# A change to a kernel

A Trainium2 kernel in raw Bass. Each change is traced through the code before it is run; then its result is given, and at the end why.

## The inputs

From the reference program:

~~~python
kernel_name = 'mk_macaron_d1_jaxref_r8_05fe4f'
~~~

The reference program's inputs, by name, type and shape:

~~~text
L0_attn_x: float32 [8, 512, 128]
L0_attn_Wq: float32 [128, 128]
L0_attn_Wk: float32 [128, 64]
L0_attn_Wv: float32 [128, 64]
L0_attn_Wo: float32 [128, 128]
L0_attn_head_scales: float32 [8]
L0_attn_head_dirs: float32 [8, 3]
L0_ffn_gate_w: float32 [16, 128]
L0_ffn_w1: float32 [16, 128, 512]
L0_ffn_w2: float32 [16, 512, 128]
~~~

## The kernel

This version passes the check below. Parts that the changes do not touch are left out, as marked.

~~~python
from contextlib import ExitStack
import numpy as np
import concourse.bass as bass
from concourse import mybir
F32 = mybir.dt.float32
BF16 = mybir.dt.bfloat16
I32 = mybir.dt.int32
ALU = mybir.AluOpType
ACT = mybir.ActivationFunctionType
X = mybir.AxisListType.X
P = 128
B, T, D = 8, 512, 128
TOKENS = B * T
TILES = TOKENS // P
TB = T // P
H, KV, HD = 8, 4, 16
G = H // KV
# ... lines 18 to 35 left out
def constants():
# ... lines 37 to 39 left out
    def add(name, a):
# ... lines 41 to 43 left out
    add("ident", np.eye(P))
# ... lines 45 to 48 left out
    add("cos", np.concatenate([cos, cos], -1))
    add("sin", np.concatenate([-sin, sin], -1))
    add("descend", np.broadcast_to(E - np.arange(E), (P, E)))
    add("base", np.broadcast_to(np.arange(E) * CAP - 1, (P, E)))
    add("token", np.arange(TB)[None, :] * P + p[:, None])
    add("nhalf", np.full((P, TB), -0.5))
# ... lines 55 to 57 left out
    add("own_head", np.broadcast_to(own_head, (P, G, KV, 2, HD)))
    add("repeat", (np.arange(H * SINKS)[None, :] % SINKS) == row)
# ... lines 60 to 63 left out
    addh("identb", np.eye(P))
# ... lines 65 to 87 left out
class Count:
# ... lines 89 to 95 left out
    def value(self):
        at = self.base + self.local
        return at if self.turn is None else self.turn * self.per + at
# ... lines 99 to 101 left out
class Bank:
    def __init__(self):
        self.last = None
    def take(self, eng, i, sem, reads, wait=lambda eng, s, value: eng.wait_ge(s, value)):
        if self.last is not None:
            s, value, at = self.last
            v = value(at if isinstance(at, int) == isinstance(i, int) else i - 1)
            if not isinstance(v, int) or v > 0:
                wait(eng, s, v)
        self.last = (sem, reads, i)
    def drain(self, eng, i):
        s, value, at = self.last
        eng.wait_ge(s, value(at if isinstance(at, int) else i - 1))
def macaron(nc, x, Wq, Wk, Wv, Wo, head_scales, head_dirs, gate_w, w1, w2, out):
# ... lines 116 to 131 left out
    with ctx:
        def sb(name, shape, dt=F32):
            return ctx.enter_context(nc.sbuf_tensor(name, shape, dt))
        def sem(name):
            return ctx.enter_context(nc.semaphore(name))
        cft = sb("cft", [P, cf.shape[1]])
        cht = sb("cht", [P, ch.shape[1]], BF16)
        tab = {k: cft[:, a:b] for k, (a, b) in at.items()}
        tab16 = {k: cht[:, a:b] for k, (a, b) in ath.items()}
        ident, identb = tab["ident"], tab16["identb"]
# ... lines 142 to 148 left out
        dirs = sb("dirs", [P, H, 3])
        hs4 = sb("hs4", [P, H])
# ... lines 151 to 193 left out
        roped = sb("roped", [P, TB, H + KV, HD])
        rtmp = sb("rtmp", [P, TB, H + KV, HD])
        dprod = sb("dprod", [P, TB, H, 3])
        dsum = sb("dsum", [P, TB, H])
        dscaled = sb("dscaled", [P, TB, H])
        part1 = sb("part1", [P, TB, H + KV, HD], BF16)
        part2 = sb("part2", [P, TB, H + KV, HD], BF16)
        rest = sb("rest", [P, TB, H + KV, HD])
# ... lines 202 to 218 left out
        on = sb("on", [P, D])
        oT = sb("oT", [P, P])
        sc = [ctx.enter_context(nc.psum_tensor(f"sc{i}", [P, 2, 512], F32)) for i in range(2)]
        b4, b5, b6, b7 = (ctx.enter_context(nc.psum_tensor(f"b{i}", [P, 512], F32)) for i in (4, 5, 6, 7))
        hid = [sc[0][:, 0, 0:CAP], sc[0][:, 1, 0:CAP], sc[1][:, 0, 0:CAP], sc[1][:, 1, 0:CAP]]
# ... lines 224 to 274 left out
        a_qkv_copied = sem("a_qkv_copied")
        a_roped = sem("a_roped")
        a_bent = sem("a_bent")
# ... lines 278 to 307 left out
        def wait(eng, s, value):
            if not isinstance(value, int) or value > 0:
                eng.wait_ge(s, value)
        def wait_apart(eng, s, value):
            if isinstance(value, int):
# ... lines 313 to 315 left out
            eng.wait_ge(s, value)
        def has(i, n):
            return not isinstance(i, int) or 0 <= i < n
        def sweep(eng, step, start, lo, hi, stop, counts=()):
            for i in range(start, lo):
                step(i)
            with eng.Fori(lo, hi) as i:
                for c, per in counts:
                    c.enter(i - lo, per)
                step(i)
            for c, per in counts:
                c.leave(hi - lo)
            for i in range(hi, stop):
                step(i)
        def sweep2(eng, step, start, lo, hi, stop, counts=()):
            for i in range(start, lo):
                step(i, i // 2, i % 2)
            with eng.Fori(lo // 2, hi // 2) as j:
                for c, per in counts:
                    c.enter(j - lo // 2, per)
                for u in range(2):
                    step(j * 2 + u, j, u)
            for c, per in counts:
                c.leave((hi - lo) // 2)
            for i in range(hi, stop):
                step(i, i // 2, i % 2)
        R_LO, R_HI = 2, B - 2
        E_LO, E_HI = 1, PAIRS - 1
        E2_LO, E2_HI = 2, PAIRS - 2
        def last_batch(b):
            return isinstance(b, int) and b == B
        def tiles(n, k):
            return xall[:, bass.ds(n, k), :]
        def rotate(v, link, u):
            half, h = HD // 2, H + KV
            two = slice(2 * u, 2 * u + 2)
# ... lines 352 to 358 stand in the diff
            sp.dma_start(xall[:, 0:TB, :], x_b[0]).then_inc(x_in[0], 16)
            sp.dma_start(cft[:, :], cf_d).then_inc(tables_in, 16)
            sp.dma_start(gw[:, :], gate_w).then_inc(tables_in, 16)
            sp.dma_start(cht[:, :], ch_d).then_inc(tables_in, 16)
            sp.dma_start(fresh[:], fresh_d).then_inc(fresh_in, 16)
            sp.dma_start(xall[:, TB:2 * TB, :], x_b[1]).then_inc(x_in[1], 16)
            for b in range(2, B):
                if b == 4:
                    sp.wait_ge(fresh_in, 16)
                    for a in range(PAIRS):
                        sp.dma_start(slots_p[0][a], fresh[:]).then_inc(fresh_out[0], 16)
                sp.wait_ge(x_in[b % 2], 16 * (b // 2))
                sp.dma_start(xall[:, TB * b:TB * (b + 1), :], x_b[b]).then_inc(x_in[b % 2], 16)
            for i in range(2):
                sp.dma_start(w1s[i][:, :], w1[i]).then_inc(w1_in[i], 16)
                sp.dma_start(w2s[i][:], w2_e[i]).then_inc(w2_in[i], 16)
            sp.dma_start(wqkv[:, 0:D], Wq).then_inc(weights_in, 16)
            sp.dma_start(wqkv[:, D:D + KV * HD], Wk).then_inc(weights_in, 16)
            sp.dma_start(wqkv[:, D + KV * HD:2 * D], Wv).then_inc(weights_in, 16)
            sp.dma_start(wo[:, :], Wo).then_inc(weights_in, 16)
            sp.dma_start(dirs[:].rearrange("p h c -> p (h c)"),
                         head_dirs.rearrange("h c -> (h c)").unsqueeze(0).to_broadcast([P, H * 3])).then_inc(weights_in, 16)
            sp.dma_start(hs4[:, :], head_scales.unsqueeze(0).to_broadcast([P, H])).then_inc(weights_in, 16)
            sp.dma_start(kT[KR:KR + MR].rearrange("r k t p -> r k (t p)"), ones_d).then_inc(weights_in, 16)
            def experts(phase):
                g0 = PAIRS * phase
                for s in range(2):
                    sp.wait_ge(scattered[s], 16 * TB * 4 * (1 + phase))
                sp.wait_ge(fresh_out[phase], 16 * PAIRS)
                sp.dma_start(rows[:, 0], slots_p[phase][0]).then_inc(rows_in, 16)
                if phase == 0:
                    sp.dma_start(x1_d, x_rows).then_inc(x_copied, 16)
                def step(p):
                    g = p + g0
                    first_pair, last_pair = isinstance(p, int) and p == 0, isinstance(p, int) and p == PAIRS - 1
                    if not last_pair:
                        sp.wait_ge(rows_in, (g + 1) * 16)
                        sp.dma_start(rows[:, bass.ds(p + 1, 1)], slots_p[phase][bass.ds(p + 1, 1)].rearrange("a p c w -> p a c w")).then_inc(rows_in, 16)
                    if not first_pair:
                        sp.wait_ge(e_yps[1], g)
                        sp.dma_start(w2s[1][:], w2_e[bass.ds(p * 2 + 1, 1)].rearrange("e p c d -> (e p) c d")).then_inc(w2_in[1], 16)
                    if last_pair and phase == 1:
                        return
                    nxt = 0 if last_pair else p * 2 + 2
                    sp.wait_ge(e_hid, (g * 2 + 1) * FC)
                    sp.dma_start(w1s[0][:, :], w1[bass.ds(nxt, 1)].rearrange("e p f -> (e p) f")).then_inc(w1_in[0], 16)
                    sp.wait_ge(e_hid, (g * 2 + 2) * FC)
                    sp.dma_start(w1s[1][:, :], w1[bass.ds(nxt + 1, 1)].rearrange("e p f -> (e p) f")).then_inc(w1_in[1], 16)
                    sp.wait_ge(e_yps[0], g + 1)
                    sp.dma_start(w2s[0][:], w2_e[bass.ds(nxt, 1)].rearrange("e p c d -> (e p) c d")).then_inc(w2_in[0], 16)
                sweep(sp, step, 0, E_LO, E_HI, PAIRS)
                if phase == 0:
                    sp.wait_ge(e_yps[1], PAIRS)
                    sp.dma_start(w2s[1][:], w2_e[1]).then_inc(w2_in[1], 16)
            experts(0)
            sp.wait_ge(x_copied, 16)
            for u in range(2):
                sp.wait_ge(e_scattered[u], 16 * PC * PAIRS // 2)
            for b in range(B):
                wait(sp, x1_in, 16 * b)
                sp.dma_start(xall[:, TB * b:TB * (b + 1), :], x1_b[b]).then_inc(x1_in, 16)
            for a in range(PAIRS):
                sp.dma_start(slots_p[1][a], fresh[:]).then_inc(fresh_out[1], 16)
            for b in range(B):
                sp.wait_ge(x_added, TB * (b + 1))
                sp.dma_start(out_b[b], xall[:, TB * b:TB * (b + 1), :]).then_inc(out_written, 16)
            experts(1)
            for u in range(2):
                sp.wait_ge(e_scattered[u], 16 * PC * PAIRS)
        @block.tensor
# ... lines 429 to 437 stand in the diff
            def r_turn(g, i, g_of):
                bank4.take(pe, i, r_xnT, lambda i: g_of(i) + 1)
                for t in range(TB):
                    pe.wait_ge(r_xn, g * TB + (t + 1))
                    last = turn(b4[:, P * t:P * (t + 1)], xn[:, t, :], ident)
                last.then_inc(r_turned, 1)
            def r_logit(g, i, g_of, bank, ps):
                pe.wait_ge(r_xnT, g + 1)
                bank.take(pe, i, r_diff, lambda i: g_of(i) + 1)
                for t in range(TB):
                    last = mm(ps[:, E * t:E * (t + 1)], xnT[:, t, :], gwT[:, :], start=(t == 0), stop=(t == TB - 1), skip_group_check=True)
                last.then_inc(r_logits, 1)
            def r_ranks(g, i, g_of):
                pe.wait_ge(r_onehot, g + 1)
                bank7.take(pe, i, r_based, lambda i: g_of(i) + 1)
                mm(b7[:, 0:TB * E], tab16["upto"], onehot[:].rearrange("p t e -> p (t e)"), start=True, stop=False, skip_group_check=True)
                for t in range(TB):
                    last = mm(b7[:, E * (t + 1):E * (TB + 1)].rearrange("p (t e) -> p t e", e=E), tab16["ones"],
                              onehot[:, t:t + 1, :].to_broadcast([P, TB - t, E]), start=False, stop=(t == TB - 1), skip_group_check=True)
                last.then_inc(r_rank, 1)
            def route_step(k, j, u):
                if has(k + 1, B):
                    r_turn(k + 1, k, lambda i: i + 1)
                if has(k, B):
                    r_ranks(k, k, lambda i: i)
                if has(k + 1, B):
                    r_logit(k + 1, k, lambda i: i + 1, bank5, b5)
            sweep2(pe, route_step, -1, R_LO, R_HI, B)
            def experts(phase):
                g0 = PAIRS * phase
                def turn_in(p):
                    g = p + g0
                    wait(pe, e_rows, (max(g - 2, g0) if isinstance(p, int) else g - 2) * PC)
                    for c in range(PC):
                        pe.wait_ge(e_xn, g * PC + (c + 1))
                        last = turn(b4[:, P * c:P * (c + 1)] if c < 4 else b5[:, 0:P], en[:, c, :], ident)
                    last.then_inc(e_turned, 1)
                def up(p, a):
# ... lines 476 to 479 left out
                    for f in range(FC):
                        wait(pe, e_gelu, (g * 2 + a - 1) * FC + f + 1)
                        mm(hid[f], w1s[a][:, P * f:P * (f + 1)], enT[:, :, HALF * a:HALF * (a + 1)],
                           start=True, stop=True).then_inc(e_hid, 1)
                def down(p, a):
# ... lines 485 to 487 left out
                    for f in range(FC):
                        pe.wait_ge(e_gelu, (g * 2 + a) * FC + f + 1)
                        last = mm(yps[a], w2s[a][:, f, :], hT[a][:, f, :], start=(f == 0), stop=(f == FC - 1))
                    last.then_inc(e_yps[a], 1)
                def turn_back(p):
# ... lines 493 to 499 left out
                    for c in range(PC):
                        last = turn(b4[:, P * c:P * (c + 1)] if c < 4 else b5[:, 0:P], yT[:, c, :], ident)
                    last.then_inc(e_back, 1)
                def step(p):
# ... lines 504 to 509 left out
                    if has(p + 1, PAIRS):
                        turn_in(p + 1)
                        if isinstance(p, int) and p == -1:
                            warm(3)
                    elif has(p, PAIRS):
# ... lines 515 to 517 left out
                    if has(p - 1, PAIRS) and not (isinstance(p, int) and p == PAIRS - 1):
                        turn_back(p - 1)
                pe.wait_ge(scattered[1], 16 * TB * 4 * (1 + phase))
                warm(8)
# ... lines 522 to 534 left out
            warm(8)
            def a_turn(bb, b):
                bank6.take(pe, b, a_xnT, lambda b: b + 4)
                for t in range(TB):
                    pe.wait_ge(a_xn, bb * TB + (t + 1))
                    last = turn(b6[:, P * t:P * (t + 1)], an[:, t, :], ident)
                last.then_inc(a_turned, 1)
            def a_project(bb, b, half):
                pe.wait_ge(a_xnT, bb + 1)
                bank6.take(pe, b, a_qkv_copied, lambda b: (b + 2) * 2 + half + 1)
                for u in range(2):
                    last = mm(b6[:, 2 * D * u:2 * D * (u + 1)], anT[:, 2 * half + u, :], wqkv[:, :],
                              start=(u == 0), stop=(u == 1), skip_group_check=True)
                last.then_inc(a_qkv, 1)
            def turn_q(n, t, bb, b, d):
                pe.wait_ge(a_stacked, bb * 2 + (t // 2 + 1))
                bank4.take(pe, b, q_copied, lambda b: b * TB + d + 1)
                for h in range(H):
                    last = turn(b4h[0:KR, P * h:P * (h + 1)], qs[:, t, h, :], identb)
                last.then_inc(q_turned, 1)
            def turn_k(n, t, b, d):
                bank4.take(pe, b, k_copied, lambda b: b * TB + d + 1)
                for j in range(KV):
                    last = turn(b4h[0:KR, P * j:P * (j + 1)], ks[:, t, j, :], identb)
                last.then_inc(k_turned, 1)
            def scores(n, t):
                pe.wait_ge(k_copied, n + 1)
                lo = 0 if t else P
                for h in range(2):
                    wait(pe, st_exp, n * 2 + h - 3)
                    for jj in range(2):
                        j = 2 * h + jj
                        bank = sc[h][:, jj, :].rearrange("p (g k) -> p g k", g=G)
                        for g in range(G):
                            last = mm(bank[:, g, lo:2 * P], qT[0:KR, j, g, t, :],
# ... lines 570 to 572 left out
            def sink_scores(t, b):
                bank7.take(pe, b, ps_diff, lambda b: b * ST + t)
                cols = b7[:, 0:H * SINKS].rearrange("p (h s) -> p h s", s=SINKS)
                if t == 1:
                    mm(cols, identb, tab16["sink1"].unsqueeze(1).to_broadcast([P, H, SINKS]), start=True, stop=False, skip_group_check=True)
                for h in range(H):
                    last = mm(cols[:, h, :], qT[0:KR, h // G, h % G, t, :], kT[0:KR, h // G, 0, 0:SINKS],
                              start=(t > 1 and h == 0), stop=(h == H - 1), skip_group_check=True)
                last.then_inc(sink_ready, 1)
            def turned_scores(n, t, h, more):
# ... lines 583 to 585 left out
                for jj in range(2):
                    j = 2 * h + jj
                    bank = sc[h][:, jj, :].rearrange("p (b g q) -> p b g q", b=2, g=G)
                    lo = 0 if t else 1
                    mm(bank[:, lo:], identb, tab16["turned_window"].rearrange("p (b q) -> p b q", b=2)[:, lo:].unsqueeze(2).to_broadcast([P, 2 - lo, G, P]),
                       start=True, stop=False, skip_group_check=True)
                    for kb in range(lo, 2):
                        last = mm(bank[:, kb], kT[:, j, t - 1 + kb, :], qT[:, j, :, t, :], start=False, stop=(kb == 1), skip_group_check=True)
                last.then_inc(st_ready, 1)
            def turn_max(n, b, d):
                pe.wait_ge(nm_split, n + 1)
                bank6.take(pe, b, nm_copied, lambda b: b * TB + d + 1)
                for g in range(G):
                    last = turn(b6h[KR:KR + MR, P * g:P * (g + 1)], nm3[:, g].rearrange("p k c -> p (k c)"), identb)
                last.then_inc(nm_turned, 1)
            def turn_sinks(t, bb, b):
                pe.wait_ge(ps_exp, bb * ST + t)
                bank6.take(pe, b, ps_copied, lambda b: b * ST + t if t < ST else b * ST)
                turn(b6[0:H * SINKS, 0:P], psk[t % 2][:, :], ident).then_inc(ps_turned, 1)
            def sink_values(b):
                bank7.take(pe, b, a_vsink, lambda b: b + 1, wait_apart)
                pe.wait_ge(v_copied, b * TB + 1)
                mm(b7[0:H * SINKS, 0:P], tab["repeat"][0:SINKS, :],
                   vaug[0:SINKS, 0].rearrange("p j c -> p (j c)"), start=True, stop=True).then_inc(a_vs, 1)
            def values(n, t, h, bb):
# ... lines 611 to 613 left out
                pe.wait_ge(st_exp, n * 2 + h + 1)
                first = 0 if t else 1
                for kb in range(first, 2):
                    for j in (2 * h, 2 * h + 1):
                        last = mm(b5[2 * HD * j:2 * HD * (j + 1), 0:G * P], vaug[:, t - 1 + kb, j, :],
                                  probs[t % 2][:, j, kb].rearrange("p g q -> p (g q)"),
                                  start=(kb == first), stop=(t == 0 and kb == 1), skip_group_check=True)
                if h == 1:
                    if t:
                        pe.wait_ge(ps_copied, bb * ST + t)
                        pe.wait_ge(a_vsink, bb + 1)
                        for g in range(G):
                            last = mm(b5[:, P * g:P * (g + 1)], vsink[:, g, :], pskT[:, :], start=False, stop=(g == G - 1), skip_group_check=True)
                    last.then_inc(pv_ready, 1)
            def turn_sums(n, b, d):
                pe.wait_ge(u_copied, n + 1)
                bank6.take(pe, b, o_normed, lambda b: b * TB + d + 1)
                for g in range(G):
                    last = turn(b6[:, P * g:P * (g + 1)], ou[:, g, :], ident)
                last.then_inc(u_turned, 1)
            def turn_out(n, b, d):
                pe.wait_ge(o_normed, n + 1)
                bank4.take(pe, b, o_copied, lambda b: b * TB + d + 1)
                turn(b4[:, 0:P], on[:, :], ident).then_inc(o_turned, 1)
            def project(n, b, d):
                pe.wait_ge(o_copied, n + 1)
                bank7.take(pe, b, x_added, lambda b: b * TB + d + 1)
                mm(b7[:, 0:D], oT[:, :], wo[:, :], start=True, stop=True).then_inc(wo_ready, 1)
            def step(b):
                for t in range(TB):
                    k = b * TB + t
                    c, d, e, f = k + 1, k + 2, k - 1, k - 2
                    tc, td, te = (t + 1) % TB, (t + 2) % TB, (t - 1) % TB
                    be, bd = b + (t - 1) // TB, b + (t + 2) // TB
                    if t == 1 and has(b, B):
# ... lines 649 to 660 stand in the diff
                        turned_scores(k, t, 0, has(c, TILES))
                    if has(e, TILES):
# ... lines 663 to 668 stand in the diff
                        r_logit(b - 2 + B, b, lambda i: i - 2 + B, bank7, b7)
                    if t == (1 if last_batch(b) else 2) and has(b - 2, B):
# ... lines 671 to 676 stand in the diff
                        values(e, te, 1, be)
                    if t == 3 and has(b - 1, B):
                        r_turn(b - 1 + B, b, lambda i: i - 1 + B)
                    if has(f, TILES):
                        project(f, b, t - 2)
                    if t < 2 and has(b + 2, B):
                        a_project(b + 2, b, t)
                        if t == 1 and isinstance(b, int) and b == -2:
                            warm(5)
                    if t == 3 and has(b + 3, B):
                        a_turn(b + 3, b)
                        if isinstance(b, int) and b < -1:
                            warm(2 if b == -3 else 5)
            for b in range(-3, B + 2):
                step(b)
            pe.wait_ge(st_exp, 2 * TILES)
            pe.wait_ge(u_copied, TILES)
            bank4.drain(pe, 0)
            bank6.drain(pe, 0)
            bank7.drain(pe, 0)
            experts(1)
        @block.scalar
        def _(act):
            act.wait_ge(gw_turned, 1)
            nc.scalar.copy(gwT[:, :], b6[:, 0:E]).then_inc(gw_copied, 1)
            def normalise(n0, dst, r, nb, done, which=range(TB)):
                for t in which:
                    nc.scalar.activation(dst[:, t, :], tiles(n0 + t, 1).rearrange("p a d -> p (a d)"), ACT.Identity,
                                         scale=r[:, t:t + 1], bias=nb[:, t:t + 1]).then_inc(done, 1)
            def r_norm_wait(g):
                wait_apart(act, r_turned, g)
                wait_apart(act, r_shift, g + 1)
            def r_copy(g):
                act.wait_ge(r_turned, g + 1)
                wait(act, r_logits, g)
# ... lines 712 to 751 left out
            def a_norm_wait(bb):
                wait_apart(act, a_turned, bb)
                wait_apart(act, a_shift, bb + 1)
            def qkv_copy(bb, half):
                act.wait_ge(a_qkv, bb * 2 + half + 1)
                wait(act, a_roped, bb * 2)
                ps = b6[:, :].rearrange("p (u h d) -> p u h d", u=2, d=HD)
                nc.scalar.copy(qkv[:, 2 * half:2 * half + 2], ps[:, :, 0:H + KV])
                nc.scalar.copy(vall[:, bass.ds(bb * TB + 2 * half, 2)].rearrange("p u k d -> p u (k d)"),
                               b6[:, :].rearrange("p (u c) -> p u c", u=2)[:, :, D + KV * HD:]).then_inc(a_qkv_copied, 1)
            def step(b):
                for t in range(TB):
# ... lines 764 to 766 left out
                    if has(f, TILES):
                        act.wait_ge(pv_ready, f + 1)
                        wait(act, u_turned, f)
                        nc.scalar.copy(ou[:].rearrange("p g q -> p (g q)"), b5[:, 0:G * P]).then_inc(u_copied, 1)
# ... lines 771 to 778 left out
                    for h in range(2):
                        if has(k, TILES):
                            act.wait_ge(st_ready, k * 2 + h + 1)
                            wait(act, pv_ready, k - 1)
                            if t:
                                nc.scalar.activation(probs[t % 2][:, 2 * h:2 * h + 2].rearrange("p j b g q -> p j (b g q)"),
                                                     sc[h][:], ACT.Exp).then_inc(st_exp, 1)
                            else:
                                nc.scalar.activation(probs[0][:, 2 * h:2 * h + 2, 1].rearrange("p j g q -> p j (g q)"),
                                                     sc[h][:, :, G * P:2 * G * P], ACT.Exp).then_inc(st_exp, 1)
# ... lines 789 to 809 left out
                    if has(c, TILES):
                        act.wait_ge(nm_turned, c + 1)
                        nc.scalar.copy(qT[KR:KR + MR, :, :, tc, :].rearrange("r k g q -> r g k q"),
                                       b6h[KR:KR + MR, 0:G * P].rearrange("r (g q) -> r g q", g=G).unsqueeze(2).to_broadcast([MR, G, KV, P])).then_inc(nm_copied, 1)
# ... lines 814 to 833 left out
        def _(dve):
            v = nc.vector
            chain = Count(vec_chain)
            def link(ins, wait=wait):
                ins.then_inc(vec_chain, 1)
                wait(dve, vec_chain, chain.up())
            def mark(ins):
                ins.then_inc(vec_chain, 1)
# ... lines 842 to 845 left out
            def fresh_ranks():
                v.tensor_copy(base[:, :], tab["base"])
                link(v.tensor_copy(tok_now[:, :], tab["token"]))
            def means(n0, st, m, ve, done):
                for t in range(TB):
                    ins = v.bn_stats(st[:, t, :], tiles(n0 + t, 1).rearrange("p a d -> p (a d)"))
                link(ins, wait_apart)
                for t in range(TB):
                    ins = v.bn_aggr(m[:, t, :], st[:, t, :])
                link(ins)
                v.tensor_scalar(ve[:, :], m[:, :, 1], EPS, None, ALU.add).then_inc(done, 1)
            def shift(m, r, nb, done):
                v.scalar_tensor_tensor(nb[:, :], m[:, :, 0], -1.0, r[:, :], ALU.mult, ALU.mult).then_inc(done, 1)
# ... lines 859 to 862 left out
            def r_route(g, s, before, ps, norm=None):
                m, r = (mv[s], rstd[s]) if norm is None else norm
                logits = ps[:, 0:TB * E].rearrange("p (t e) -> p t e", e=E)
                dve.wait_ge(r_logits, g + 1)
                largest = mark(v.tensor_reduce(lmax[:, :], logits, X, ALU.max))
                need(largest)
                v.tensor_tensor(ldiff[:], logits, lmax[:, :].unsqueeze(2).to_broadcast([P, TB, E]), ALU.subtract).then_inc(r_diff, 1)
                dve.wait_ge(r_diff, g + 1)
                candidates = mark(v.scalar_tensor_tensor(cand[:], ldiff[:], 0.0, tab["descend"].unsqueeze(1).to_broadcast([P, TB, E]), ALU.is_equal, ALU.mult))
                need(candidates)
                chosen = mark(v.tensor_reduce(first[:, :], cand[:], X, ALU.max))
                need(chosen)
                v.tensor_tensor(onehot[:], cand[:], first[:, :].unsqueeze(2).to_broadcast([P, TB, E]), ALU.is_equal).then_inc(r_onehot, 1)
# ... lines 876 to 879 left out
                v.tensor_scalar(tok_now[:, :], tok_now[:, :], float(T), None, ALU.add)
            def r_place(g, s):
                dve.wait_ge(r_exp, g + 1)
                mark(v.tensor_reduce(lsum[:, :], lexp[:], X, ALU.add))
                dve.wait_ge(r_rank, g + 1)
                placed = mark(v.tensor_tensor(place[:], b7[:, 0:TB * E].rearrange("p (t e) -> p t e", e=E),
                                              base[:, :].unsqueeze(1).to_broadcast([P, TB, E]), ALU.add))
                v.tensor_scalar(limit[:, :], first[:, :], -float(CAP), float((E + 1) * CAP), ALU.mult, ALU.add)
                need(placed)
                own = mark(v.tensor_tensor(place[:], place[:], onehot[:], ALU.mult))
                v.tensor_tensor(base[:, :], b7[:, TB * E:(TB + 1) * E], base[:, :], ALU.add).then_inc(r_based, 1)
                doubled = mark(v.tensor_scalar(lsum[:, :], lsum[:, :], 2.0, None, ALU.mult))
                need(own)
                slotted = mark(v.tensor_reduce(slot[:, :], place[:], X, ALU.add))
# ... lines 894 to 896 left out
                link(v.tensor_tensor(valid[:, :], slot[:, :], limit[:, :], ALU.is_lt))
                link(v.scalar_tensor_tensor(slot[:, :], slot[:, :], NOWHERE, valid[:, :], ALU.subtract, ALU.mult))
                v.tensor_scalar(slot_i[s][:, :], slot[:, :], NOWHERE, None, ALU.add).then_inc(r_slots, 1)
            def route_step(k, j, u):
                if has(k + 1, B):
                    r_shift_of(k + 1, (u + 1) % 2)
                if has(k, B):
                    r_route(k, u, j * (16 * TB), b5)
# ... lines 905 to 911 left out
            def experts(phase):
                g0 = PAIRS * phase
                def norm(p):
# ... lines 915 to 917 left out
                    for c in range(PC):
                        r = rows[:, bass.ds(p, 1), c, :].rearrange("p a w -> p (a w)")
                        v.tensor_scalar(en[:, c, :], r[:, 0:D], r[:, MEAN:MEAN + 1], r[:, RSTD:RSTD + 1], ALU.subtract, ALU.mult).then_inc(e_xn, 1)
                def copy_in(p):
# ... lines 922 to 925 left out
                    v.tensor_copy(enT[:, 4, :], b5[:, 0:P]).then_inc(e_xT, 1)
                def add_back(p, u, before):
# ... lines 928 to 932 left out
                    for c in range(PC):
                        v.scalar_tensor_tensor(yrow[u][:, c, :], b4[:, P * c:P * (c + 1)] if c < 4 else b5[:, 0:P],
                                               r[:, c, WEIGHT:WEIGHT + 1], r[:, c, 0:D], ALU.mult, ALU.add).then_inc(e_rows, 1)
                def step(p, j, u):
                    if has(p + 1, PAIRS):
                        norm(p + 1)
                        copy_in(p + 1)
                    if has(p - 1, PAIRS):
                        add_back(p - 1, (u + 1) % 2, j + (u - 1) + g0 // 2)
                sweep2(dve, step, -1, E2_LO, E2_HI, PAIRS + 1)
            experts(0)
            dve.wait_ge(weights_in, 16 * N_WEIGHTS)
            v.tensor_scalar(wqkv[:, 0:D], wqkv[:, 0:D], SCALE, None, ALU.mult)
            v.tensor_scalar(hs4[:, :], hs4[:, :], 1.0 / SCALE, None, ALU.mult).then_inc(weights_scaled, 1)
            dve.wait_ge(weights_scaled, 1)
            fresh_ranks()
            def maxima(n, t, b):
                for h in range(2):
                    wait_apart(dve, s_ready, n * 2 + h + 1)
                    lo = 0 if t else P
                    for i in range(H // 2):
                        ins = v.tensor_tensor_reduce(junk[:, H // 2 * h + i, lo:], sc[h][:, i // G, 2 * P * (i % G) + lo:2 * P * (i % G + 1)], tab16["window"][:, lo:],
                                                     scale=1.0, scalar=MASKED, op0=ALU.add, op1=ALU.max, accum_out=mx[:, H // 2 * h + i:H // 2 * h + i + 1])
                    ins.then_inc(s_maxed, 1)
                sinks = b7[:, 0:H * SINKS].rearrange("p (h s) -> p h s", s=SINKS)
                if t:
                    dve.wait_ge(sink_ready, b * ST + t)
                    link(v.tensor_reduce(nsink[:, :], sinks, X, ALU.max, negate=True))
                    link(v.scalar_tensor_tensor(nm[:, :], mx[:, :], -1.0, nsink[:, :], ALU.mult, ALU.min))
                else:
                    dve.wait_ge(s_maxed, n * 2 + 2)
                    link(v.tensor_scalar(nm[:, :], mx[:, :], -1.0, None, ALU.mult))
                wait(dve, nm_turned, n)
                m3 = nm3[:].rearrange("p g k c -> p k g c")
                mg = nm[:, :].rearrange("p (k g) -> p k g", g=G)
                rg = nrest[:, :].rearrange("p (k g) -> p k g", g=G)
                link(v.tensor_copy(m3[:, :, :, 0], mg))
                link(v.tensor_tensor(rg, mg, m3[:, :, :, 0], ALU.subtract))
                link(v.tensor_copy(m3[:, :, :, 1], rg))
                v.tensor_tensor(m3[:, :, :, 2], rg, m3[:, :, :, 1], ALU.subtract).then_inc(nm_split, 1)
# ... lines 973 to 989 stand in the diff
                if half == 0:
# ... lines 991 to 998 stand in the diff
                    v.tensor_copy(q5[:, t, :, 3:5, :], part2[:, t, 0:H].unsqueeze(2).to_broadcast([P, H, 2, HD]))
                    v.tensor_copy(k5[:, t, :, 1:6:2, :], part1[:, t, H:].unsqueeze(2).to_broadcast([P, KV, 3, HD]))
                    ins = v.tensor_copy(k5[:, t, :, 0:5:4, :], part2[:, t, H:].unsqueeze(2).to_broadcast([P, KV, 2, HD]))
                ins.then_inc(a_stacked, 1)
            def add(n):
                dve.wait_ge(wo_ready, n + 1)
                xf = tiles(n, 1).rearrange("p a d -> p (a d)")
                v.tensor_tensor(xf, b7[:, 0:D], xf, ALU.add).then_inc(x_added, 1)
            def output(n):
                dve.wait_ge(u_turned, n + 1)
                o5 = b6[:, 0:G * P].rearrange("p (g j u d) -> p g j u d", g=G, u=2, d=HD)
                link(v.reciprocal(rden[:], o5[:, :, :, 1, 0]))
                wait(dve, o_turned, n)
                v.tensor_tensor(on[:, :].rearrange("p (j g d) -> p g j d", g=G, d=HD), o5[:, :, :, 0],
                                rden[:].unsqueeze(3).to_broadcast([P, G, KV, HD]), ALU.mult).then_inc(o_normed, 1)
            def step(b):
                for t in range(TB):
                    k = b * TB + t
                    c, f = k + 1, k - 2
                    if t == 1 and has(b, B):
                        dve.wait_ge(a_vs, b + 1)
                        wait(dve, pv_ready, b * TB)
                        v.tensor_tensor(vsink[:], b7[0:H * SINKS, 0:P].unsqueeze(1).to_broadcast([H * SINKS, G, P]),
                                        tab["own_head"][0:H * SINKS, :].rearrange("p (g c) -> p g c", g=G), ALU.mult).then_inc(a_vsink, 1)
                    if t == 2 and has(b + 3, B):
                        dve.wait_ge(a_rstd, b + 4)
                        shift(amv, arstd, anbias, a_shift)
                    if has(c, TILES):
                        maxima(c, (t + 1) % TB, b)
                    if has(f, TILES):
                        output(f)
# ... lines 1030 to 1036 stand in the diff
                    if t == 1:
                        if has(b + 3, B):
# ... lines 1039 to 1045 stand in the diff
                            r_place(b - 2 + B, b % 2)
                        if has(b - 1, B):
                            dve.wait_ge(x_added, b * TB)
                            dve.wait_ge(r_xn, (b - 1 + B) * TB)
                            means((b - 1) * TB, stats, mv[0], veps, r_var)
# ... lines 1051 to 1061 stand in the diff
                step(b)
            experts(1)
        @block.gpsimd
        def _(pool):
            gp = nc.gpsimd
            chain = Count(pool_chain)
            def link(ins):
                ins.then_inc(pool_chain, 1)
                pool.wait_ge(pool_chain, chain.up())
            gp.memset(vaug[:, :, :, HD:2 * HD], 1.0)
            pool.wait_ge(tables_in, 48)
            def rstds(g, ve, r, var, done):
                pool.wait_ge(var, g + 1)
                gp.tensor_tensor(r[:, :], ve[:, :], tab["nhalf"], ALU.pow).then_inc(done, 1)
            def scatter(g, s, phase, which=range(TB)):
                wait_apart(pool, r_slots, g + 1)
                wait_apart(pool, r_payx, g + 1)
                for t in which:
                    gp.indirect_dma_start(out=slots_d[phase], out_offset=bass.IndirectOffsetOnAxis(ap=slot_i[s][:, t:t + 1], axis=0),
                                          in_=pay[s][:, t, :], in_offset=None, bounds_check=E * CAP - 1, oob_is_err=False).then_inc(scattered[s], 16)
            def route_step(k, j, u):
                if has(k + 2, B):
                    rstds(k + 2, veps, rstd[u], r_var, r_rstd)
                if has(k, B):
                    if isinstance(k, int) and k == 0:
                        pool.wait_ge(fresh_out[0], 16 * PAIRS)
                    scatter(k, u, 0)
            sweep2(pool, route_step, -2, R_LO, R_HI, B)
            def experts(phase):
                g0 = PAIRS * phase
                to = out_rows if phase else x1_d
                def step(p, j, u):
                    for c in range(PC):
                        wait_apart(pool, e_rows, (p + g0) * PC + (c + 1))
                        gp.indirect_dma_start(out=to, out_offset=bass.IndirectOffsetOnAxis(ap=ytok[u][:, c:c + 1], axis=0),
                                              in_=yrow[u][:, c, :], in_offset=None, bounds_check=TOKENS - 1, oob_is_err=False).then_inc(e_scattered[u], 16)
                sweep2(pool, step, 0, E2_LO, E2_HI, PAIRS)
            pool.wait_ge(x_copied, 16)
# ... lines 1100 to 1108 stand in the diff
                    d = k + 2
                    if has(d, TILES):
                        pool.wait_ge(a_qkv_copied, (b + (t + 2) // TB) * 2 + 2)
                        wait(pool, pv_ready, k)
                        gp.tensor_copy(vaug[:, (t + 2) % TB, :, 0:HD], vall[:, bass.ds(d, 1)].rearrange("p a k d -> p (a k) d")).then_inc(v_copied, 1)
                    if t == 1 and has(b + 3, B):
                        rstds(b + 3, aveps, arstd, a_var, a_rstd)
                    if t == 1 and has(b + 2, B):
                        rope(b + 2)
                    if t < 3 and 0 <= b - 3 < B - 2:
                        scatter(b - 3 + B, (b - 1) % 2, 1, (t + 1,))
                    if t == 2 and last_batch(b):
                        scatter(b - 2 + B, 0, 1, (0,))
                    if t == 2 and has(b - 1, B):
                        rstds(b - 1 + B, veps, rstd[0], r_var, r_rstd)
                    if t == 3 and isinstance(b, int) and b == 1:
                        pool.wait_ge(fresh_out[1], 16 * PAIRS)
                    if t == 3 and has(b - 2, B):
                        scatter(b - 2 + B, b % 2, 1, (0,) if b < B else (1, 2, 3) if last_batch(b) else range(TB))
            for b in range(-3, B + 2):
                step(b)
            pool.wait_ge(out_written, 16 * B)
            experts(1)
ROUTE_LINKS = 12
_INS = ["L0_attn_x", "L0_attn_Wq", "L0_attn_Wk", "L0_attn_Wv", "L0_attn_Wo", "L0_attn_head_scales", "L0_attn_head_dirs",
        "L0_ffn_gate_w", "L0_ffn_w1", "L0_ffn_w2"]
def kernel(**inputs):
    import numpy as _np
    import concourse.bacc as _bacc
    from concourse import mybir as _mybir
    from concourse.bass_utils import run_bass_kernel_spmd as _run
    nc = _bacc.Bacc("TRN2", target_bir_lowering=False, num_devices=1)
    arrays, args = {}, []
    for name in _INS:
        a = _np.ascontiguousarray(inputs[name])
        arrays[f"in_{name}"] = a
# ... lines 1145 to 1149 left out
~~~

## The check

Each version is built for the chip and then run in the instruction-level simulator with its race detector on. The run must end, and the outputs must be finite and agree with the reference within bounds. A version can fail by a data race, a semaphore race, a deadlock, NaN or inf, wrong values, a read of memory that it has not written, or a refusal by the build. The simulator fills memory that was never written with NaN and refuses most reads of bytes that still belong to an earlier tile.

## Change 1, to the kernel above

~~~diff
--- before.py
+++ after.py
@@ -352,7 +352,7 @@
             v.tensor_tensor(roped[:, two], qkv[:, two], cos4[:, two].unsqueeze(2).to_broadcast([P, 2, h, HD]), ALU.mult)
             v.tensor_tensor(rtmp[:, two, :, 0:half], qkv[:, two, :, half:], sin4[:, two, 0:half].unsqueeze(2).to_broadcast([P, 2, h, half]), ALU.mult)
             link(v.tensor_tensor(rtmp[:, two, :, half:], qkv[:, two, :, 0:half], sin4[:, two, half:].unsqueeze(2).to_broadcast([P, 2, h, half]), ALU.mult))
-            v.tensor_tensor(roped[:, two], roped[:, two], rtmp[:, two], ALU.add).then_inc(a_roped, 1)
+            return v.tensor_tensor(roped[:, two], roped[:, two], rtmp[:, two], ALU.add)
         block = ctx.enter_context(nc.Block())
         @block.sync
         def _(sp):
@@ -429,9 +429,9 @@
         def _(pe):
             mm, turn = nc.tensor.matmul, nc.tensor.transpose
             bank4, bank5, bank6, bank7 = Bank(), Bank(), Bank(), Bank()
-            def warm(n):
+            def warm(n, into=sc[1][:, 1, :]):
                 for _ in range(n):
-                    mm(sc[1][:, 1, :], identb, cht[:, 0:512], start=True, stop=True)
+                    mm(into, identb, cht[:, 0:512], start=True, stop=True)
             pe.wait_ge(tables_in, 48)
             bank6.take(pe, 0, gw_copied, lambda i: 1)
             turn(b6[:, 0:E], gw[:, :], ident[0:E, 0:E]).then_inc(gw_turned, 1)
@@ -649,12 +649,16 @@
                         sink_values(b)
                     if has(c, TILES):
                         scores(c, tc)
+                        if c == 0:
+                            warm(2, b5[:, :])
                         if tc:
                             sink_scores(tc, b)
                     if has(e, TILES) and te:
                         turn_sinks(te, be, b)
                     if has(d, TILES):
                         turn_q(d, td, bd, b, t + 2)
+                        if d < 2:
+                            warm(4, b5[:, :])
                     if has(f, TILES):
                         turn_sums(f, b, t - 2)
                     if has(k, TILES):
@@ -663,6 +667,8 @@
                         values(e, te, 0, be)
                     if has(d, TILES):
                         turn_k(d, td, b, t + 2)
+                        if d < 2:
+                            warm(4, b5[:, :])
                     if has(k, TILES):
                         turned_scores(k, t, 1, has(c, TILES))
                     if t == 0 and has(b - 2, B):
@@ -671,6 +677,8 @@
                         r_ranks(b - 2 + B, b, lambda i: i - 2 + B)
                     if has(c, TILES):
                         turn_max(c, b, t + 1)
+                        if c < 2:
+                            warm(3, b5[:, :])
                     if has(f, TILES):
                         turn_out(f, b, t - 2)
                     if has(e, TILES):
@@ -973,17 +981,29 @@
                 if t:
                     wait(dve, ps_exp, b * ST + t - 1)
                     v.tensor_tensor(psd[:], sinks, nm[:, :].unsqueeze(2).to_broadcast([P, H, SINKS]), ALU.add).then_inc(ps_diff, 1)
-            def bend(bb):
-                dve.wait_ge(a_roped, bb * 2 + 2)
-                q3 = roped[:, :, 0:H, 0:3]
-                d4 = dirs[:].unsqueeze(1).to_broadcast([P, TB, H, 3])
-                link(v.tensor_tensor(dprod[:], q3, d4, ALU.mult))
-                link(v.tensor_reduce(dsum[:], dprod[:], X, ALU.add))
-                link(v.tensor_tensor(dscaled[:], dsum[:], hs4[:, :].unsqueeze(1).to_broadcast([P, TB, H]), ALU.mult))
-                link(v.tensor_tensor(dprod[:], dscaled[:].unsqueeze(3).to_broadcast([P, TB, H, 3]), d4, ALU.mult))
-                link(v.tensor_tensor(q3, q3, dprod[:], ALU.add))
-                link(v.tensor_copy(part1[:], roped[:]))
-                v.tensor_tensor(rest[:], roped[:], part1[:], ALU.subtract).then_inc(a_bent, 1)
+            def bend(bb, two=slice(0, TB)):
+                n = two.stop - two.start
+                q3 = roped[:, two, 0:H, 0:3]
+                d4 = dirs[:].unsqueeze(1).to_broadcast([P, n, H, 3])
+                link(v.tensor_tensor(dprod[:, two], q3, d4, ALU.mult))
+                link(v.tensor_reduce(dsum[:, two], dprod[:, two], X, ALU.add))
+                link(v.tensor_tensor(dscaled[:, two], dsum[:, two], hs4[:, :].unsqueeze(1).to_broadcast([P, n, H]), ALU.mult))
+                link(v.tensor_tensor(dprod[:, two], dscaled[:, two].unsqueeze(3).to_broadcast([P, n, H, 3]), d4, ALU.mult))
+                link(v.tensor_tensor(q3, q3, dprod[:, two], ALU.add))
+                link(v.tensor_copy(part1[:, two], roped[:, two]))
+                return v.tensor_tensor(rest[:, two], roped[:, two], part1[:, two], ALU.subtract)
+            def first_half():
+                dve.wait_ge(a_qkv_copied, 1)
+                link(rotate(v, link, 0))
+                link(bend(0, slice(0, 2)))
+                link(v.tensor_copy(part2[:, 0:2], rest[:, 0:2]))
+                stack_half(0, a_roped)
+            def second_half():
+                dve.wait_ge(a_roped, 2)
+                bend(0, slice(2, TB)).then_inc(a_bent, 1)
+                dve.wait_ge(a_bent, 1)
+                link(v.tensor_copy(part2[:, 2:TB], rest[:, 2:TB]))
+                stack_half(1)
             q5 = qs[:].rearrange("p t h (s d) -> p t h s d", s=NP)
             k5 = ks[:].rearrange("p t h (s d) -> p t h s d", s=NP)
             def stack(bb, half):
@@ -991,8 +1011,12 @@
                     dve.wait_ge(a_bent, bb + 1)
                     link(v.tensor_copy(part2[:], rest[:]))
                 wait(dve, k_turned, (bb - 1) * TB + 2 * half + 2)
+                stack_half(half)
+            def stack_half(half, half_read=None):
                 two = slice(2 * half, 2 * half + 2)
-                v.tensor_tensor(q5[:, two, :, 5, :], rest[:, two, 0:H], part2[:, two, 0:H], ALU.subtract)
+                ins = v.tensor_tensor(q5[:, two, :, 5, :], rest[:, two, 0:H], part2[:, two, 0:H], ALU.subtract)
+                if half_read is not None:
+                    ins.then_inc(half_read, 1)
                 v.tensor_tensor(k5[:, two, :, 2, :], rest[:, two, H:], part2[:, two, H:], ALU.subtract)
                 for t in (2 * half, 2 * half + 1):
                     v.tensor_copy(q5[:, t, :, 0:3, :], part1[:, t, 0:H].unsqueeze(2).to_broadcast([P, H, 3, HD]))
@@ -1030,7 +1054,7 @@
                     if t == 1 and last_batch(b):
                         r_place(b - 2 + B, b % 2)
                     if t == 0:
-                        if has(b + 1, B):
+                        if has(b + 1, B) and b + 1:
                             stack(b + 1, 0)
                         if has(b - 2, B):
                             r_route(b - 2 + B, b % 2, 16 * TB * (4 + (b - 2) // 2), b7, (mv[0], rstd[0]))
@@ -1039,7 +1063,7 @@
                             dve.wait_ge(x1_in, (b + 4) * 16)
                             wait(dve, a_xn, (b + 3) * TB)
                             means((b + 3) * TB, astats, amv, aveps, a_var)
-                        if has(b + 1, B):
+                        if has(b + 1, B) and b + 1:
                             stack(b + 1, 1)
                     if t == 2:
                         if has(b - 2, B) and not last_batch(b):
@@ -1051,11 +1075,12 @@
                     if t == 3:
                         if has(b - 1, B):
                             r_shift_of(b - 1 + B, 0)
-                        if isinstance(b, int) and b == -2:
-                            dve.wait_ge(a_qkv_copied, 2)
-                            rotate(v, link, 1)
-                        if has(b + 2, B):
-                            bend(b + 2)
+                        if b == -2:
+                            first_half()
+                            second_half()
+                        elif has(b + 2, B):
+                            dve.wait_ge(a_roped, (b + 2) * 2 + 2)
+                            bend(b + 2).then_inc(a_bent, 1)
                     if has(f, TILES):
                         add(f)
             for b in range(-3, B + 2):
@@ -1100,9 +1125,9 @@
             experts(0)
             def rope(bb):
                 wait(pool, a_bent, bb)
-                for u in range(1 if isinstance(bb, int) and bb == 0 else 2):
+                for u in range(0 if bb else 1, 2):
                     pool.wait_ge(a_qkv_copied, bb * 2 + u + 1)
-                    rotate(gp, link, u)
+                    rotate(gp, link, u).then_inc(a_roped, 1)
             def step(b):
                 for t in range(TB):
                     k = b * TB + t
~~~

### Trace

1. Hunks in order.
- `rotate` returns its last add instead of incrementing `a_roped`.
- `warm` gains `into`, default `sc[1][:, 1, :]`.
- PE `step` gets four warm calls into `b5[:, :]`: 2 after `scores` at c == 0, 4 after `turn_q` at d < 2, 4 after `turn_k` at d < 2, 3 after `turn_max` at c < 2.
- `bend` takes a slice `two` and returns its last instruction. `first_half` and `second_half` are new; they touch `roped`, `rtmp`, `dprod`, `dsum`, `dscaled`, `part1`, `part2`, `rest`, `qs`, `ks`, `a_roped`, `a_bent`, `a_stacked`.
- `stack` is split, with `stack_half(half, half_read)` as its tail.
- `stack(b + 1, ·)` is skipped when b + 1 == 0.
- DVE at t == 3: for b == -2 the two halves run, otherwise wait, `bend`, increment `a_bent`.
- Pool `rope`: batch 0 now does only u = 1 (it was u = 0), and increments `a_roped` itself.

2. Count of `a_roped`. Batch 0: Pool runs `range(1, 2)`, one increment. DVE gives one on the first instruction of `stack_half(0, a_roped)`. Total 2. Batch 1: `range(0, 2)` on Pool gives 3 and 4. Batch 7 ends at 16. The waits are `dve.wait_ge(a_roped, 2)`, then `(b + 2) * 2 + 2` (4 for batch 1), and ACT's `wait(act, a_roped, bb * 2)`. All ask for even values.

3. Can two Pool increments meet a wait for 2 while the DVE one is missing? Pool's second increment is in `rope(1)`, behind `wait(pool, a_bent, 1)`. `a_bent` reaches 1 in `second_half`, after DVE has waited for `a_roped` 2. So 2 always means one increment from each engine, and no wait asks for 1.

4. What the DVE increment promises. ACT's `qkv_copy(1, 0)` overwrites `qkv[:, 0:2]` after `a_roped` 2. The DVE readers of those bytes are the three multiplies of `rotate(v, link, 0)`; the third is linked, the final add is linked too, and the `bend` chain follows before the increment. The reads are complete. Pool's reads of `qkv[:, 2:4]` precede its linked third multiply and its final add. ACT is held correctly for both halves.

5. RAW in `first_half`. `dve.wait_ge(a_qkv_copied, 1)`: the first half's increment sits on the `vall` copy, which follows the `qkv` copy in ACT's FIFO. The Trainium skill warns that DVE's drain alone does not make a same-engine read-after-write safe, so each pair needs a wait. `rotate`: third multiply linked before the add; add linked before `bend`. `bend`: product, reduce, scale, product, add and the `part1` copy are each linked; the subtract into `rest` is linked by the caller; the `part2` copy is linked. `stack_half` then reads `rest`, `part1`, `part2`, all awaited. The nested `link(rotate(v, link, 0))` counts the inner link first, in issue order, so `chain.up()` values match.

6. `second_half`. It waits for 2, hence Pool's `roped[:, 2:4]` is done. `bend(0, slice(2, TB))` touches only tiles 2 and 3 of every buffer, while the unlinked tail of `stack_half(0)` touches tiles 0 and 1. The subtract increments `a_bent`, DVE waits for it, then `part2[:, 2:TB]` is copied and linked, and `stack_half(1)` reads tiles 2 and 3. Meanwhile Pool's batch 0 work uses `roped[:, 2:4]` and `rtmp[:, 2:4]`, disjoint from DVE's `0:2`.

7. `a_bent` = 1 frees Pool to run `rope(1)`, overwriting all of `roped` and `rtmp`. Are reads of `roped` left? The first half's last reader, its subtract, was linked; the second half's last reader carries the increment. `stack_half` does not read `roped`. Closed.

8. Shapes. With n = 2, `q3` is [P, 2, 8, 3], `d4` is broadcast to [P, 2, 8, 3], `dsum[:, two]` is [P, 2, 8], and `hs4` is broadcast to [P, 2, 8]. For the default slice n = TB = 4, as before. All are SBUF operands of the same ranks as the old ones. `dirs` and `hs4` are in place after `weights_in` and `weights_scaled`.

9. Coverage of `qs` and `ks`. `stack_half` writes q slots 5, 0-2, 3-4 and k slots 2, 1/3/5, 0/4, for two tiles, then adds 1 to `a_stacked`. Batch 0 gets 1 and 2 from the two halves. Batch 1 comes from `stack(1, 0)` and `stack(1, 1)` at b = 0, giving 3 and 4. PE waits `bb * 2 + (t // 2 + 1)`: 1, 1, 2, 2, then 3. The removed batch 0 `stack` calls had a `k_turned` wait of -2 or 0, which `wait` skips, and an `a_bent` 1 wait, replaced inside `second_half`.

10. Deadlock at b = -2, t = 3? `first_half` needs `a_qkv_copied` 1 and `second_half` needs Pool's `rope(0)`. Pool reaches it at b = -2, t = 1, after `rstds(1)`, which needs `a_var` from DVE's `means` at b = -2, t = 1, already passed. `rope(0)` needs `a_qkv_copied` 2, that is PE's `a_project(0, 1)` at b = -2, t = 1 and an ACT copy whose `a_roped` wait is 0. DVE's `shift` for batch 1 is at t = 2, before the block. Nothing in that chain waits on the block. `rope(1)` on Pool is at b = -1, t = 1, later than DVE's release. Later batches keep their order: `bend(1)` at b = -1, t = 3 waits for 4, from Pool at t = 1.

11. Can `bend(1)` overwrite `part1`, `rest` or `part2` while stacking reads them? Batch 0's stacking precedes it on DVE's strict FIFO, with linked means and maxima work in between. Batch 1 is stacked at b = 0, t = 0 and 1, before `bend(2)` at b = 0, t = 3.

12. The warm writes to `b5`. d = 0 is k = -2 (b = -1, t = 2); d = 1 is k = -1; c = 0 is k = -1; c = 1 is k = 0. The last warm is after `turn_max(1)` at k = 0. The first `values` is e = 0 at k = 1, so nothing live is overwritten: `values(0)` is later in PE order, and ACT's `b5` copy waits for `pv_ready` 1.

13. Earlier readers of `b5`: the expert phase's DVE reads in `copy_in` and `add_back`, and the routing logits. The first warm follows `turn_q(0)`, whose `a_stacked` 1 wait is met by a DVE instruction issued after `experts(0)` and after many waits. That same chain passes through ACT's attention-phase `a_qkv_copied`, so ACT has left the expert phase too. In attention, routing logits use `bank7, b7`. No collision on bank 5.

14. `has_written` after the warms: all quadrants of the bank have bits set. `values` has `start=(kb == first)` and each j owns partitions 32j to 32j+31, a whole quadrant, so each start clears just its own zone. At t = 0 the single block also stops. No warm residue is added. Each warm is start and stop, 512 fp32 columns, exactly one bank, reading `identb` and `cht`, loaded at `tables_in` 48.

15. The default `into=sc[1][:, 1, :]` is the former target, evaluated after `sc` exists. `b` is a Python int in every attention step, so `if bb`, `b == -2` and `c < 2` are plain tests. `first_half` names `stack_half` before its definition but runs later. `a_roped` passed as `half_read` is the semaphore object. Left-out allocation lines could hold aliases; nothing printed shows one for `qs`, `ks` or the part buffers.

16. Weighing. No fault found. The riskiest new access is PE's full-bank write to `b5` at k = -2, closed by `pe.wait_ge(a_stacked, bb * 2 + (t // 2 + 1))` before it and by PE order ahead of `values(0)`. Next is the split ownership of `a_roped`, closed by `wait(pool, a_bent, bb)`. The arithmetic for each tile is unchanged. The forecast is that the version passes.

Verdict before the run: it passes the check (chance of passing: 90 in 100).

### Result

The version passed the check. It also gave the right result on a Trainium2 chip.

## Why change 1 passed

A near version failed with a semaphore race:

~~~text
SemaphoreRace: Pool (I-8727) increments semaphore 157:a_roped from 1 to 2 and is not ordered after DVE (I-6137)'s wait for it >= 1, which can be met by DVE (I-6135) (incremented it to 1) and also by this update: on hardware the wait may pass after either.
~~~

From that version to this one:

~~~diff
--- before.py
+++ after.py
@@ -353,5 +353,5 @@
             v.tensor_tensor(rtmp[:, two, :, 0:half], qkv[:, two, :, half:], sin4[:, two, 0:half].unsqueeze(2).to_broadcast([P, 2, h, half]), ALU.mult)
             link(v.tensor_tensor(rtmp[:, two, :, half:], qkv[:, two, :, 0:half], sin4[:, two, half:].unsqueeze(2).to_broadcast([P, 2, h, half]), ALU.mult))
-            v.tensor_tensor(roped[:, two], roped[:, two], rtmp[:, two], ALU.add).then_inc(a_roped, 1)
+            return v.tensor_tensor(roped[:, two], roped[:, two], rtmp[:, two], ALU.add)
         block = ctx.enter_context(nc.Block())
         @block.sync
@@ -995,9 +995,8 @@
             def first_half():
                 dve.wait_ge(a_qkv_copied, 1)
-                rotate(v, link, 0)
-                dve.wait_ge(a_roped, 1)
+                link(rotate(v, link, 0))
                 link(bend(0, slice(0, 2)))
                 link(v.tensor_copy(part2[:, 0:2], rest[:, 0:2]))
-                stack_half(0)
+                stack_half(0, a_roped)
             def second_half():
                 dve.wait_ge(a_roped, 2)
@@ -1014,7 +1013,9 @@
                 wait(dve, k_turned, (bb - 1) * TB + 2 * half + 2)
                 stack_half(half)
-            def stack_half(half):
+            def stack_half(half, half_read=None):
                 two = slice(2 * half, 2 * half + 2)
-                v.tensor_tensor(q5[:, two, :, 5, :], rest[:, two, 0:H], part2[:, two, 0:H], ALU.subtract)
+                ins = v.tensor_tensor(q5[:, two, :, 5, :], rest[:, two, 0:H], part2[:, two, 0:H], ALU.subtract)
+                if half_read is not None:
+                    ins.then_inc(half_read, 1)
                 v.tensor_tensor(k5[:, two, :, 2, :], rest[:, two, H:], part2[:, two, H:], ALU.subtract)
                 for t in (2 * half, 2 * half + 1):
@@ -1127,5 +1128,5 @@
                 for u in range(0 if bb else 1, 2):
                     pool.wait_ge(a_qkv_copied, bb * 2 + u + 1)
-                    rotate(gp, link, u)
+                    rotate(gp, link, u).then_inc(a_roped, 1)
             def step(b):
                 for t in range(TB):
~~~

Two engines now finish halves of batch 0: DVE runs `rotate(v, link, 0)`, and Pool runs `rotate(gp, link, u)` for u = 1. Each adds 1 to `a_roped`, and nothing orders the two increments.

With no order between the two, a wait for 1 would be safe if the increment that it did not count were ordered after that wait; here no wait asks for 1. The printed waits ask for `wait_ge(a_roped, 2)`, `(b + 2) * 2 + 2` and `bb * 2`, all even. `wait(pool, a_bent, bb)` holds Pool's next increment until DVE has passed its wait for 2.

The near version had `dve.wait_ge(a_roped, 1)` right after `rotate(v, link, 0)`. The message says that DVE's wait (I-6137) can be met by DVE I-6135 or by Pool I-8727. I-6135 is likely the add of DVE's own `rotate`, and I-8727 Pool's add for u = 1. Pool's increment could release DVE before its own add into `roped[:, 0:2]` had landed. That effect on data was not run.

Here `link(rotate(v, link, 0))` makes DVE wait on `vec_chain`, its own semaphore. DVE's share of `a_roped` moves to the first instruction of `stack_half(0, a_roped)`. The rule, from the message: a wait must not be meetable by different unordered increments.

The trace in hindsight. The forecast was right. Steps 2 and 3 decided it: a count of 2 for batch 0, only even thresholds, and `no wait asks for 1`. Step 5 closed the read that the near version guarded with the raced wait, through `add linked before bend`. Recounted: Pool's `range(1, 2)` gives one increment, DVE gives one, batch 1 reaches 4, batch 7 reaches 16, and PE's `a_stacked` waits are 1, 1, 2, 2, then 3.

Step 15 rested in part on left-out allocation lines for possible aliases; the pass shows no such conflict in that run. The result also settles the doubts over the `b5` warms and over deadlock in that run.

To carry over. When work that increments one semaphore is split between two engines, check that every wait needs the increments of both, or that each increment it does not count is ordered after that wait or after the increments that it counts. An engine needing only its own result can wait on a semaphore that the other does not touch.
